# Graph attention layer, then thirty residual feed-forward passes over node chunks

A Trainium2 kernel in raw Bass, and a series of changes to it. Each change is traced through the code, then its result is given.

The first half projects the nodes, runs a segmented softmax over the edges in 124 steps and leaves running sums in `sums` and per-node rows in `haug`. The second half joins, for each node tile, a row gathered from `sums` by Pool into `S` with a row loaded from `haug` by SP into `own`, adds the result to `X` and normalises it into `Hs`. It then makes 750 chunk visits, in which ACT does `tanh` and `silu`, Pool does `add` and `root`, PE does `product`, and DVE does `stats`, `moments` and `affine`; SP turns the far chunks by DMA transpose. The later parts' gather and join work is dealt out to fixed steps of that chunk loop by `PLANS`. Each engine runs its own queue, and only counted semaphores such as `s_scaled`, `s_joined`, `s_own[b]`, `s_tanh` and `s_aff` order the rings and slots between queues.

## The inputs

The reference program's inputs, by name, type and shape:

~~~text
x: float32 [6250, 256]
src: int32 [206250]
dst: int32 [206250]
L0_gnn_W: float32 [256, 256]
L0_gnn_att_src: float32 [4, 64]
L0_gnn_att_dst: float32 [4, 64]
L0_gnn_bias: float32 [256]
L0_ffn_ln_w: float32 [256]
L0_ffn_ln_b: float32 [256]
L0_ffn_W: float32 [256, 256]
L0_ffn_b: float32 [256]
~~~

## The kernel

This version passes the check below. Parts that the changes do not touch are left out, as marked.

~~~python
import itertools
import concourse.bass as bass
from concourse import mybir
from contextlib import ExitStack
F32 = mybir.dt.float32
I32 = mybir.dt.int32
I16 = mybir.dt.int16
U32 = mybir.dt.uint32
U16 = mybir.dt.uint16
BF16 = mybir.dt.bfloat16
ALU = mybir.AluOpType
ACT = mybir.ActivationFunctionType
AX = mybir.AxisListType
N, C, H, HID = 6250, 256, 4, 64
E_IN = 206250
P = 128
NT = -(-N // P)
NODES = P * NT
FULL = N // NT
REST = N - FULL * NT
assert FULL == P - 1
HR = HID + 1
SUMS = H * HR
ROW = SUMS + H
T = 13
STEPS = 124
CW = T * STEPS
EPAD = P * CW
E_LAST = E_IN - (P - 1) * CW
assert 0 < E_LAST <= CW
R = 4
TURNS = STEPS // R
assert TURNS * R == STEPS
L = T + 1
FLY = 6
LATE = STEPS - 5
SB = 403
NSB = EPAD // SB
assert NSB * SB == EPAD and NSB == 4 * P and CW == 4 * SB
NS = NT + 1
BATCH = [0, 2, 5, *range(10, NS + 1, 5)]
assert BATCH[-1] == NS
RL = 14
QT = 7
NQ = NT // QT
assert NQ * QT == NT
NEG = -1.0e30
SLOPE = 0.2
EPS = 1e-5
PAD_DST = 8191
ITERS = 30
CH = 2
NC = -(-NT // CH)
SHORT = NT - (NC - 1) * CH
assert CH == 2 and SHORT == 1
FT = [0, 4, 8, 14, 21, 28, 35, 42, NT]
NF = len(FT) - 1
FRONT = 3
JOIN = FT[FRONT] // CH
assert FT[FRONT] == CH * JOIN
OWN_ACT = [2, 2, 3]
assert all(b - a == QT for a, b in zip(FT[FRONT:], FT[FRONT + 1:]))
HS = 100.0
class Plan:
    def __init__(self, fetch, pace, below, share, norm, own, scale, step, mean, root, ready, every):
        n = QT
        self.at = dict(fetch=(fetch, pace, n), below=(below, 1, 1), share=(share, 1, 1), norm=(norm, 1, 1), own=(own, step, n),
                       scale=(scale, step, n), join=(scale + 1, step, n), both=(scale + 2, step, n),
                       spread=(scale + 3, step, n), mean=(mean, 1, 1), root=(root, 1, 1), ready=(ready, every, n))
    def last(self, stage):
        first, every, count = self.at[stage]
        return first + every * (count - 1)
PLANS = {FRONT: Plan(-QT, 1, 3, 9, 7, 13, 9, 3, 32, 37, 39, 1)}
for b in range(FRONT + 1, NF):
    q = 24 + 80 * (b - FRONT - 1)
    PLANS[b] = Plan(q, 8, q + 54, q + 62, q + 63, q + 70, q + 70, 11, q + 141, q + 148, q + 151, 3)
def due(q, stage):
    for b, plan in PLANS.items():
        first, every, count = plan.at[stage]
        i = q.n - first
        if 0 <= i < every * count and i % every == 0:
            return b, i // every
    return None
# ... lines 84 to 92 left out
ALL = ITERS * NC
FAR0, EARLY = 42, 48
ROUND, APART, WIDE, THIRD = FT[FRONT - 1] // CH, JOIN, 10, 4
FAVOUR = 8
# ... lines 97 to 106 left out
ORDER = passes()
SEEN = {}
FORMER = []
# ... lines 110 to 114 left out
FAR = [q >= FAR0 and q % 3 != 2 and j != NC - 1 for q, j in enumerate(ORDER)]
def tally(marks):
    return list(itertools.accumulate(int(m) for m in marks))
def ring_tally(marks, ring):
    seen, of = [0] * ring, []
    for q, m in enumerate(marks):
        seen[q % ring] += int(m)
        of.append(seen[q % ring])
    return of
NEARS = tally(not f for f in FAR)
FARS = tally(FAR)
SENT = ring_tally(FAR, RT)
TURNED = ring_tally(FAR, RX)
ROOTS = [q + 1 if q < FAR0 else FAR0 + (q - FAR0) // G3 + 1 for q in range(ALL)]
BEHIND = 2
def lag(*lags):
    return lambda n: lags[n >= LONG]
LONG = FAR0 + 9
SILU, SPLIT, COPYING, PRODUCT, ROOTING, LEAD, AFFINE = lag(1, 2), lag(2, 3), lag(3, 4), lag(4, 4), lag(3, 3), lag(-3, -3), lag(2, 2)
DONE = {q + BEHIND + 2: j for j, q in SEEN.items()}
FINISHED = {DONE[d]: n + 1 for n, d in enumerate(sorted(DONE))}
SPACED = 3
def stores():
    at, free = {}, 0
    for q, j in sorted((q, j) for j, q in SEEN.items()):
        step = q + BEHIND + 6
        if q < ALL - WIDE:
            step = max(step, free)
            free = step + SPACED
        at[step] = j
    assert len(at) == NC
    return at
STORES = stores()
class At:
    def __init__(self, n):
        self.n = n
        self.runs = 0 <= n < ALL
        if self.runs:
            self.j, self.far = ORDER[n], FAR[n]
            self.w = SHORT if self.j == NC - 1 else CH
            self.u, self.v, self.t, self.x = n % RX, n % RV, n % RT, NEARS[n] % 2
    def late(self, lag):
        return [At(q) for q in range(self.n - 6, self.n + 6) if 0 <= q < ALL and q + lag(q) == self.n]
    def on(self, d):
        return At(self.n + d)
class Chain:
    def __init__(self, eng, sem):
        self.eng, self.sem, self.base, self.n, self.reg = eng, sem, 0, 0, 0
    def add(self, ins):
        self.n += 1
        return ins.then_inc(self.sem, 1)
    def mark(self):
        return self.base + self.n
    def wait(self, mark=None):
        self.eng.wait_ge(self.sem, self.reg + (self.mark() if mark is None else mark))
def turns(eng, count, body, chain=None, written=1):
    for i in range(written):
        start = chain.n if chain else 0
# ... lines 173 to 182 left out
    if chain:
        assert chain.n == per
        chain.base, chain.n, chain.reg = chain.base + per * (count - written), 0, 0
def back(i, u, lag, ring):
    turns_back = (max(lag - u, 0) + ring - 1) // ring
    if isinstance(i, int) and i < turns_back:
        return None
    return i - turns_back, u - lag + turns_back * ring
def schedule(stages, ring):
    def body(i):
        for u in range(ring):
            for stage, lag in stages:
                at = back(i, u, lag, ring)
                if at:
                    stage(*at)
    return body
def drain(stages, ring, steps):
    for extra in range(max(lag for _, lag in stages)):
        for stage, lag in stages:
            if lag > extra:
                k = steps + extra - lag
                stage(k // ring, k % ring)
def part_tiles(b):
    return b * QT, (b + 1) * QT
def wait_count(eng, sem, count):
    if isinstance(count, int) and count <= 0:
        return
    eng.wait_ge(sem, count)
def node_rows(ap, t0, t1):
    pieces = []
# ... lines 213 to 218 left out
def build(nc, x, src, dst, gW, att_src, att_dst, gbias, ln_w, ln_b, fW, fb, out):
    dram = dict(
        srcp=nc.dram_tensor("srcp", (EPAD,), U32).ap(),
        dstp=nc.dram_tensor("dstp", (NSB, SB), I16).ap(),
        haug=nc.dram_tensor("haug", (NODES, ROW), F32).ap(),
        adn=nc.dram_tensor("adn", (NODES, 2 * H), F32).ap(),
        adz=nc.dram_tensor("adz", (EPAD + NODES, H), F32).ap(),
        sums=nc.dram_tensor("sums", (EPAD + 1, ROW), F32).ap(),
    )
    with ExitStack() as ctx:
        sb = lambda name, shape, dt=F32: ctx.enter_context(nc.sbuf_tensor(name, shape, dt))
        sem = lambda name: ctx.enter_context(nc.semaphore(name))
        res = dict(
            ident=sb("ident", [P, P]),
            ones=sb("ones", [P, P]),
            X=sb("X", [P, NT, C]),
# ... lines 235 to 246 left out
            WT=sb("WT", [P, 2, C]),
# ... lines 248 to 251 left out
        with nc.Block() as block:
            @block.sync
            def _(sp):
                attend[0](sp)
                iterate[0](sp)
            @block.gpsimd
            def _(pool):
                attend[1](pool)
                iterate[1](pool)
            @block.scalar
            def _(act):
                attend[2](act)
                iterate[2](act)
            @block.vector
            def _(dve):
                attend[3](dve)
                iterate[3](dve)
            @block.tensor
            def _(pe):
                attend[4](pe)
                iterate[4](pe)
def attention(nc, sem, res, dram, x, src, dst, gW, att_src, att_dst, gbias, ln_w, ln_b, fW, fb):
# ... lines 274 to 278 left out
    WID = ROW + 2 * H
    ZR = (EPAD + NODES) // P
    assert ZR * P == EPAD + NODES
    with ExitStack() as ctx:
        sb = lambda name, shape, dt=F32: ctx.enter_context(nc.sbuf_tensor(name, shape, dt))
        KEEP = sb("KEEP", [P, CW])
        ZC = sb("ZC", [P, CW])
        AD = sb("AD", [P, H, CW])
        junk = ZC[:, 0:CW // 2].bitcast(BF16)
        G = sb("G", [P, R, T, ROW])
        assert R == 4
        early = G[:, 0:2, :, :].rearrange("p r t f -> p (r t f)")
        HROW = 2 * QT * ROW
        assert HROW + RL * SB // 2 <= 2 * T * ROW
        hrow = early[:, 0:HROW].rearrange("p (a t f) -> p a t f", a=2, t=QT)
        LR = early[:, HROW:HROW + RL * SB // 2].bitcast(I16).rearrange("p (a c) -> p a c", a=RL)
# ... lines 295 to 313 left out
        JB = 3
# ... lines 315 to 323 left out
        RS = sb("RS", [P, 2, H, HR, T])
        flat, flat1 = (RS[:, n, :, :, :].rearrange("p h f t -> p (h f t)") for n in range(2))
        assert CW + JB * 512 // 2 + 4 * P + C <= SUMS * T
        D = flat1[:, 0:CW].bitcast(I32)
# ... lines 328 to 360 left out
        psum = ctx.enter_context(nc.psum_tensor("psum", [P, 8 * 512], F32))
        bank = [psum[:, i * 512:(i + 1) * 512] for i in range(8)]
        HB = 4
# ... lines 364 to 435 left out
        def by_head(ap):
            return ap.rearrange("p (h l) -> p h l", l=L)
        def gathered(eng, k):
            for q in range(FLY):
                eng.wait_ge(s_g[q], 16 * (((k + 1) * T - q + FLY - 1) // FLY))
        def sync_prepare(sp):
            sp.wait_ge(s_dpad, 1)
# ... lines 443 to 469 left out
        def load_idx(sp, turn):
            if turn >= 2:
                gathered(sp, (turn - 1) * R - 1)
            sp.dma_start(idx[:, turn % 2, :],
                         srcp.rearrange("(p c) -> p c", c=CW)[:, turn * R * T:(turn + 1) * R * T]).then_inc(s_idx[turn % 2], 16)
# ... lines 475 to 481 left out
        def scalar_prepare(act):
# ... lines 483 to 491 left out
            def count_blocks(i):
                if i >= JB:
                    act.wait_ge(s_sign, i - JB + 1)
                nc.scalar.activation(junk1[:, i % JB, :], ps_last[:, :], ACT.Sign, bias=nid_half[:, i:i + 1], scale=-1.0,
                                     accum_out=sign1[:, i:i + 1]).then_inc(s_sign, 1)
            def copy_x(t):
                act.wait_ge(s_xt, t + 1)
                if t >= 2:
                    act.wait_ge(s_h, t - 1)
                nc.scalar.activation(xT[:, t % 2, :, :], ps_xt[t % 2][:, 0:C].rearrange("p (k n) -> p k n", k=2),
                                     ACT.Copy).then_inc(s_xtc, 1)
            def logits(t):
                act.wait_ge(s_h, t + 1)
                act.wait_ge(s_rstd, t + 1)
                nc.scalar.activation(adsum[:, t, :], ps_h[t % HB][:, ROW:WID], ACT.Copy, scale=rstd[:, t:t + 1]).then_inc(s_adsum, 1)
            act.wait_ge(s_iota, 1)
            nc.scalar.activation(decay[:, 0, 0:1], ones[:, 0:1], ACT.Sign)
# ... lines 509 to 521 left out
            def resets(k):
                u = k % R
                return nc.scalar.activation(by_head(reset[:, u, 0:H * L])[:, :, 1:L],
                                            ZC[:, k * T:(k + 1) * T].unsqueeze(1).to_broadcast([P, H, T]), ACT.Copy)
            def keeps(k):
                wait_count(act, s_sums, H * (k - 1))
                nc.scalar.activation(keep[:, k % 2, :, 1:T], KEEP[:, k * T + 1:(k + 1) * T].unsqueeze(1).to_broadcast([P, HR, T - 1]),
                                     ACT.Copy)
# ... lines 530 to 562 left out
        def gpsimd_prepare(pool):
# ... lines 564 to 579 left out
            def find_row(i):
# ... lines 581 to 586 left out
                pool.indirect_dma_start(out=LR[:, i % RL, :], out_offset=None, in_=dstp[:, :],
                                        in_offset=bass.IndirectOffsetOnAxis(ap=cidx[:, i:i + 1], axis=0),
                                        ).then_inc(s_lr[i % RL], 16)
            def root(b):
                t0, t1 = b * QT, (b + 1) * QT
                pool.wait_ge(s_stats, b + 1)
                ch.wait()
                g.tensor_tensor(rstd[:, t0:t1], ve[:, t0:t1], half_neg[:, t0:t1], ALU.pow).then_inc(s_rstd, QT)
            for i in range(NS):
                find_row(i)
# ... lines 597 to 626 left out
        def vector_prepare(dve):
# ... lines 628 to 673 left out
            def count_edges(i):
# ... lines 675 to 677 left out
                v.tensor_scalar(junk2[:, i % JB, :], LR[:, i % RL, :], nid[:, i:i + 1], 0.0, ALU.is_lt, ALU.add,
                                accum_out=cnt2[:, i:i + 1]).then_inc(s_cnt2, 1)
            def stats(t):
                b = t // QT
                if t % QT == 0:
                    dve.wait_ge(s_x[b], 48 if t < REST else 32)
                ins = v.bn_stats(bst[:, t, :], X[:, t, :])
                if t % QT == QT - 1:
                    ch.add(ins)
                    ch.wait()
                    t0, t1 = b * QT, (b + 1) * QT
                    for t in range(t0, t1):
                        last = v.bn_aggr(mv[:, t, :], bst[:, t, :])
                    ch.add(last)
                    ch.wait()
                    v.tensor_scalar(ve[:, t0:t1], mv[:, t0:t1, 1], EPS, None, ALU.add).then_inc(s_stats, 1)
# ... lines 694 to 707 left out
            LAG = 40
# ... lines 709 to 776 left out
        def vector_attend(dve):
# ... lines 778 to 808 left out
            def below_max(k):
                u = k % R
                ch.wait(max(done["bm"], done["msg"]))
                v.tensor_tensor(el[:, k % 2, :], lz[:, u, :], bm[:, u, :], ALU.subtract).then_inc(s_el, 1)
                v.tensor_copy(by_head(lz[:, (u + 1) % R, :])[:, :, 0:1], by_head(bm[:, u, :])[:, :, T:L])
# ... lines 814 to 837 left out
            for k in range(STEPS):
# ... lines 839 to 847 left out
                if k >= LATE:
                    carry_in(k)
                    for h in range(H):
                        sums_of(k, h)
        def tensor_prepare(pe):
            mm = nc.tensor.matmul
            pe.wait_ge(s_iota, 1)
            pe.wait_ge(s_lastd, 1)
            mm(ps_last[:, :], ones[:, :], lastd[:, :, :].rearrange("p j q -> p (j q)"), start=True, stop=True).then_inc(s_lastbc, 1)
            pe.wait_ge(s_w2, 1)
            for k in range(2):
                last = mm(ps_b[:, 0:WID], ones[:, :], W2[:, k, :], start=(k == 0), stop=(k == 1))
            last.then_inc(s_colsum, 1)
            def transposes(t):
                if t % QT == 0:
                    pe.wait_ge(s_x[t // QT], 48 if t < REST else 32)
                if t >= 2:
                    pe.wait_ge(s_xtc, t - 1)
                for k in range(2):
                    last = nc.tensor.transpose(ps_xt[t % 2][:, k * P:(k + 1) * P], X[:, t, k * P:(k + 1) * P], ident[:, :])
                last.then_inc(s_xt, 1)
            def project(t):
                pe.wait_ge(s_xtc, t + 1)
                if t >= HB:
                    pe.wait_ge(s_hrow, t - HB + 1)
                for k in range(2):
                    last = mm(ps_h[t % HB][:, 0:WID], xT[:, t % 2, k, :], W2c[:, k, :], start=(k == 0), stop=(k == 1))
                last.then_inc(s_h, 1)
            for t in range(NT + 1):
                if t < NT:
                    transposes(t)
                if t == 1:
                    pe.wait_ge(s_center, 1)
                if t:
                    project(t - 1)
            pe.wait_ge(s_center, 2)
            pe.wait_ge(s_xtc, NT)
            for a in range(2):
                for k in range(2):
# ... lines 887 to 899 left out
        def scalar_fix(act):
# ... lines 901 to 905 left out
            nc.scalar.activation(escale, ediff, ACT.Exp).then_inc(s_escale, 1)
        def tensor_fix(pe):
            pe.wait_ge(s_tdiag, 1)
            nc.tensor.matmul(ps_trow, ones[:, :], tdiag.rearrange("p h q -> p (h q)"), start=True, stop=True).then_inc(s_trow, 1)
            pe.wait_ge(s_tw, 1)
            for h in range(H):
                last = nc.tensor.transpose(ps_twT[:, h * P:(h + 1) * P], tw[:, h, :], ident[:, :])
            last.then_inc(s_twT, 1)
            pe.wait_ge(s_twc, 1)
            for h in range(H):
                last = nc.tensor.matmul(ps_tsum[:, h * HR:(h + 1) * HR], twT[:, h, :], tail[:, h * HR:(h + 1) * HR],
# ... lines 917 to 954 left out
        def gpsimd(pool):
            gpsimd_prepare(pool)
            gpsimd_attend(pool)
            gpsimd_fix(pool)
        def scalar(act):
            scalar_prepare(act)
            act.wait_ge(s_init, 2)
            scalar_attend(act)
            scalar_fix(act)
        def vector(dve):
            vector_prepare(dve)
            vector_attend(dve)
            vector_fix(dve)
        def tensor(pe):
            tensor_prepare(pe)
            tensor_fix(pe)
        return sync, gpsimd, scalar, vector, tensor, s_merged
def scan_ffn(nc, sem, res, dram, out, s_merged):
# ... lines 973 to 975 left out
    with ExitStack() as ctx:
        sb = lambda name, shape, dt=F32: ctx.enter_context(nc.sbuf_tensor(name, shape, dt))
        Hs = sb("Hs", [P, NT, C])
        own = sb("own", [P, 2, QT, ROW])
        S = sb("S", [P, 2, QT, ROW])
        th, h1, hs = (sb(n, [P, RT, CH * C]) for n in ("th", "h1", "hs"))
        h2, h2T = (sb(n, [P, RX, CH * C]) for n in ("h2", "h2T"))
        turned = nc.dram_tensor("turned", (RX, P, 2 * CH * C), U16).ap()
# ... lines 984 to 992 left out
        psum = ctx.enter_context(nc.psum_tensor("ps", [P, 8 * 512], F32))
# ... lines 994 to 1006 left out
        s_weighted = sem("s_weighted")
        s_joined = sem("s_joined")
        s_taken = sem("s_taken")
        s_scaled = sem("s_scaled")
        s_agg = sem("s_agg")
        s_added = sem("s_added")
        s_x1var = sem("s_x1var")
        s_x1root = sem("s_x1root")
        s_norm = sem("s_norm")
        s_aff = sem("s_aff")
        s_tanh = sem("s_tanh")
        s_add = sem("s_add")
        s_silu = sem("s_silu")
        s_ve = sem("s_ve")
        s_r = sem("s_r")
        s_xp = sem("s_xp")
        s_h2T = sem("s_h2T")
        s_prod = sem("s_prod")
        s_dffn = sem("s_dffn")
        s_bn = sem("s_bn")
        s_pffn = sem("s_pffn")
        s_split = sem("s_split")
        s_sent = [sem(f"s_sent{n}") for n in range(RT)]
        s_turned = [sem(f"s_turned{n}") for n in range(RX)]
        s_fin = sem("s_fin")
        s_out = sem("s_out")
        FIRST, MID, LAST = 0, 1, 2
        def chunk_rows(ap, j, w):
            return ap[:, j * CH:j * CH + w, :].rearrange("p a c -> p (a c)")
        def iterate(step, after):
            for q in range(ALL + after):
                step(At(q))
        def pieces(b):
            n = FT[b + 1] - FT[b]
            if b == FRONT - 1:
                return [(0, QT - n // 2, 0, n // 2), (1, QT - n // 2, n // 2, n)]
            if b == FRONT:
                return [(0, 0, 0, FT[1]), (1, 0, FT[1], n)]
            return [(b % 2, 0, 0, n)]
        def tiles_before(b):
            return QT * (b - FRONT)
        def sync(sp):
            def own_rows(b):
                t0, t1 = FT[b:b + 2]
                sp.dma_start(own[:, b % 2, 0:t1 - t0, :], haug.rearrange("(p i) c -> p i c", i=NT)[:, t0:t1, :]).then_inc(s_own[b], 16)
            def send(q):
                sp.wait_ge(s_split, FARS[q.n])
                wait_count(sp, s_turned[q.u], 16 * (TURNED[q.n] - 1))
                sp.dma_start(turned[q.u, :, :], hs[:, q.t, :].bitcast(U16)).then_inc(s_sent[q.t], 16)
            def turn(q):
                sp.wait_ge(s_sent[q.t], 16 * SENT[q.n])
                wait_count(sp, s_prod, q.n + 1 - RX)
                sp.dma_start_transpose(h2T[:, q.u, :].bitcast(U16).rearrange("p (b n) -> p b n", n=2 * P),
                                       turned[q.u, :, :].rearrange("p (l c) -> (p l) c", l=2)).then_inc(s_turned[q.u], 16)
            parts = [0]
            def store(j):
                sp.wait_ge(s_fin, FINISHED[j])
                for p0, p1, t0, t1, rows in node_rows(out, j * CH, min((j + 1) * CH, NT)):
                    sp.dma_start(rows, X[p0:p1, t0:t1, :]).then_inc(s_out, 16)
                    parts[0] += 1
            sp.wait_ge(s_merged, 16)
            for b in range(FRONT + 2):
                if b == 2:
                    sp.wait_ge(s_scaled, 1)
                if b > 2:
                    sp.wait_ge(s_agg, b - 2)
                own_rows(b)
            def own_row(b, i):
                t = FT[b] + i
                sp.wait_ge(s_joined, tiles_before(b - 2) + i + 1)
                sp.dma_start(own[:, b % 2, i, :], haug.rearrange("(p i) c -> p i c", i=NT)[:, t, :]).then_inc(s_own[b], 16)
            loads = {}
            for b in range(FRONT + 2, NF):
                first, every, count = PLANS[b - 2].at["join"]
                for i in range(count):
                    loads[first + every * i + 4] = b, i
            def step(p):
                if p.runs and p.far:
                    send(p)
                q = p.on(-1)
                if q.runs and q.far:
                    turn(q)
                if p.n in loads:
                    own_row(*loads[p.n])
                if p.n in STORES:
                    store(STORES[p.n])
            iterate(step, BEHIND + 7)
            sp.wait_ge(s_out, 16 * parts[0])
        def gpsimd(pool):
            pool.wait_ge(s_merged, 16)
            ch = Chain(pool, s_pffn)
            g = nc.gpsimd
            def end_row(b, i):
                t = FT[b] + i
                wait_count(pool, s_S[t % FLY], 16 * (t // FLY))
                if b == FRONT and i in (0, FT[1]):
                    pool.wait_ge(s_scaled, 1 if i == 0 else 2)
                if b == FRONT + 1 and i == 0:
                    pool.wait_ge(s_scaled, FRONT)
                if b == FRONT + 1 and i < FT[1]:
                    pool.wait_ge(s_weighted, i + 1)
                if i == 0 and b >= FRONT + 2:
                    pool.wait_ge(s_weighted, tiles_before(b - 1))
                n, slot, first, _ = next(piece for piece in pieces(b) if piece[2] <= i < piece[3])
                pool.indirect_dma_start(out=S[:, n, slot + i - first, :], out_offset=None, in_=sums[:, :],
                                        in_offset=bass.IndirectOffsetOnAxis(ap=end_idx[:, t:t + 1], axis=0),
                                        ).then_inc(s_S[t % FLY], 16)
            def roots(b):
                t0, t1 = FT[b:b + 2]
                pool.wait_ge(s_x1var, b + 1)
                ch.add(g.tensor_tensor(rstd[:, t0:t1], ve[:, t0:t1], half_neg[:, t0:t1], ALU.pow))
                ch.wait()
                g.tensor_tensor(nmr[:, t0:t1], rstd[:, t0:t1], nmean[:, t0:t1], ALU.mult).then_inc(s_x1root, 1)
            def own_tile(b, i):
                if i == 0:
                    pool.wait_ge(s_own[b], 16 if b < FRONT + 2 else 16 * QT)
                    pool.wait_ge(s_part, b + 1)
                o = own[:, b % 2, i, 0:SUMS].rearrange("p (h f) -> p h f", h=H)[:, :, 0:HID]
                g.tensor_tensor(o, o, part[:, b % 2, 1, i, :].unsqueeze(2).to_broadcast([P, H, HID]), ALU.mult).then_inc(s_ownt, 1)
            def add(q):
                pool.wait_ge(s_tanh, q.n + 1)
                wait_count(pool, s_silu, q.n + 1 - RT)
                pool.nop(nofuse=True)
                n = q.w * C
                g.tensor_tensor(h1[:, q.t, 0:n], chunk_rows(Hs, q.j, q.w), th[:, q.t, 0:n], ALU.add).then_inc(s_add, 1)
            def root(q, count):
                last = q.n + count - 1
                pool.wait_ge(s_ve, last + 1)
                wait_count(pool, s_aff, last + 1 - RV)
                of = slice(q.v, q.v + count)
                g.tensor_tensor(rs[:, of, :], cmv[:, of, :, 1], half_neg[:, 0:count * CH].rearrange("p (a c) -> p a c", c=CH),
                                ALU.pow).then_inc(s_r, 1)
            for b in range(FRONT):
                for i in range(FT[b + 1] - FT[b]):
                    end_row(b, i)
            roots(0)
            end_row(FRONT, 0)
            end_row(FRONT, 1)
            add(At(0))
            add(At(1))
            end_row(FRONT, 2)
            end_row(FRONT, 3)
            roots(1)
            root(At(0), 1)
            root(At(1), 1)
            add(At(2))
            add(At(3))
            roots(2)
            end_row(FRONT, 4)
            end_row(FRONT, 5)
            end_row(FRONT, 6)
            root(At(2), 1)
            root(At(3), 1)
            add(At(4))
            def step(p):
                if p.n < 5:
                    return
                if due(p, "fetch"):
                    end_row(*due(p, "fetch"))
                if due(p, "root"):
                    roots(due(p, "root")[0])
                if p.runs:
                    add(p)
                if due(p, "own"):
                    own_tile(*due(p, "own"))
                for q in p.late(ROOTING):
                    if 4 <= q.n < FAR0:
                        root(q, 1)
                    if q.n >= FAR0 and q.n % G3 == G3 - 1:
                        root(q.on(1 - G3), G3)
            iterate(step, 4)
        def scalar(act):
            def shares(b):
                act.wait_ge(s_below, b + 1)
                n = FT[b + 1] - FT[b]
                nc.scalar.activation(share[:, b % 2, :, 0:n, :], apart[:, b % 2, :, 0:n, :], ACT.Tanh, scale=0.5).then_inc(s_share, 1)
            def own_tile(b, i):
                if i == 0:
                    act.wait_ge(s_own[b], 16)
                    act.wait_ge(s_part, b + 1)
                for h in range(H):
                    o = own[:, b % 2, i, h * HR:h * HR + HID]
                    last = nc.scalar.activation(o, o, ACT.Copy, scale=part[:, b % 2, 1, i, h:h + 1])
                return last
            def normalise(b, i):
                t = FT[b] + i
                if i == 0:
                    act.wait_ge(s_x1root, b + 1)
                last = nc.scalar.activation(Hs[:, t, :], X[:, t, :], ACT.Identity,
                                            scale=rstd[:, t:t + 1], bias=nmr[:, t:t + 1])
                if t % CH or t == NT - 1:
                    last.then_inc(s_norm, 1)
            def front_own(b):
                for i in range(OWN_ACT[b]):
                    last = own_tile(b, i)
                last.then_inc(s_ownw, 1)
            def front_rows(b, chunk):
                for i in range(CH * chunk, CH * (chunk + 1)):
                    normalise(b, i)
            def silu(q):
                n = q.w * C
                act.wait_ge(s_add, q.n + 1)
                wait_count(act, s_ve, q.n + 1 - RX)
                if q.n >= RX:
                    before = q.n - RX
                    if FAR[before]:
                        act.wait_ge(s_split, FARS[before])
                    else:
                        act.wait_ge(s_xp, NEARS[before])
                nc.scalar.activation(h2[:, q.u, 0:n], h1[:, q.t, 0:n], ACT.Silu, scale=1.0 / HS).then_inc(s_silu, 1)
            def copy_t(q):
                n = q.w * C
                act.wait_ge(s_xp, NEARS[q.n])
                wait_count(act, s_prod, q.n + 1 - RX)
                nc.scalar.activation(h2T[:, q.u, 0:n], ps_x[q.x][:, 0:n], ACT.Copy).then_inc(s_h2T, 1)
            def split(q):
                act.wait_ge(s_silu, q.n + 1)
                wait_count(act, s_sent[q.t], 16 * (SENT[q.n] - 1))
                nc.scalar.activation(hs[:, q.t, :].bitcast(U16).rearrange("p (l c) -> p l c", l=2),
                                     h2[:, q.u, :].bitcast(U16).rearrange("p (c l) -> p l c", l=2), ACT.Copy).then_inc(s_split, 1)
            def tanh(q):
                n = q.w * C
                if FORMER[q.n] is None:
                    act.wait_ge(s_norm, q.j + 1)
                else:
                    act.wait_ge(s_aff, FORMER[q.n] + 1)
                wait_count(act, s_add, q.n + 1 - RT)
                act.nop(nofuse=True)
                nc.scalar.activation(th[:, q.t, 0:n], chunk_rows(Hs, q.j, q.w), ACT.Tanh, scale=1.0 / HS).then_inc(s_tanh, 1)
            act.wait_ge(s_merged, 16)
            nc.scalar.activation(spare[:, :], half_neg[:, 0:1], ACT.Silu)
            shares(0)
            front_own(0)
# ... lines 1240 to 1261 left out
            def step(p):
                if p.n <= 4:
                    return
                if due(p, "share"):
                    shares(due(p, "share")[0])
                if THIRD <= p.n < THIRD + JOIN - ROUND:
                    front_rows(FRONT - 1, p.n - THIRD)
                if due(p, "ready"):
                    normalise(*due(p, "ready"))
                if p.runs:
                    tanh(p)
                for q in p.late(SPLIT):
                    if q.far:
                        split(q)
                for q in p.late(SILU):
                    if q.n >= 4:
                        silu(q)
                for q in p.late(COPYING):
                    if q.n >= 4 and not q.far:
                        copy_t(q)
            iterate(step, 4)
        def vector(dve):
            dve.wait_ge(s_merged, 16)
            ch = Chain(dve, s_dffn)
            v = nc.vector
            ch.add(v.memset(cst[:, :, :, 6:8], 0.0))
            ch.add(v.memset(cst[:, :, :, 8:9], C * EPS))
            ch.wait()
            def shares(b):
                t0, t1 = FT[b:b + 2]
                i, n = b % 2, t1 - t0
                for q in range(FLY):
                    dve.wait_ge(s_S[q], 16 * ((t1 - q + FLY - 1) // FLY))
                for m, slot, i0, i1 in pieces(b):
                    gathered, alone = S[:, m, slot:slot + i1 - i0, SUMS:ROW], eself[:, t0 + i0:t0 + i1, :]
                    v.tensor_tensor(apart[:, i, 0, i0:i1, :], gathered, alone, ALU.subtract)
                    last = v.tensor_tensor(apart[:, i, 1, i0:i1, :], alone, gathered, ALU.subtract)
                last.then_inc(s_below, 1)
# ... lines 1300 to 1318 left out
            def tile_heads(ap, width):
                return ap[:, :, 0:H * width].rearrange("p t (h f) -> p t h f", h=H)[:, :, :, 0:HID]
            def weighted(to, rows, b, a, i0, i1):
                return v.tensor_tensor(tile_heads(to, HID if a == 0 else HR), tile_heads(rows, HR),
                                       part[:, b % 2, a, i0:i1, :].unsqueeze(3).to_broadcast([P, i1 - i0, H, HID]), ALU.mult)
            def gathered(b):
                for m, slot, i0, i1 in pieces(b):
                    last = weighted(Hs[:, FT[b] + i0:FT[b] + i1, :], S[:, m, slot:slot + i1 - i0, :], b, 0, i0, i1)
                return last
            def gathered_tile(b, i):
                n, slot, first, _ = next(piece for piece in pieces(b) if piece[2] <= i < piece[3])
                return v.tensor_tensor(ps_m.rearrange("p (h f) -> p h f", h=H), S[:, n, slot + i - first, 0:SUMS].rearrange("p (h f) -> p h f", h=H)[:, :, 0:HID],
                                       ps_part[:, b % 2, i, :].unsqueeze(2).to_broadcast([P, H, HID]), ALU.mult)
            def joined(b, i):
                to = ps_m.rearrange("p (h f) -> p h f", h=H)
                return v.tensor_tensor(to, to, own[:, b % 2, i, 0:SUMS].rearrange("p (h f) -> p h f", h=H)[:, :, 0:HID], ALU.add)
            def own_rows(b, i0, i1):
                o = own[:, b % 2, i0:i1, :]
                return weighted(o, o, b, 1, i0, i1)
            def added(b, i0, i1, agg):
                xs = X[:, FT[b] + i0:FT[b] + i1, :].rearrange("p t c -> p (t c)")
                return v.scalar_tensor_tensor(out=xs, in0=agg, scalar=0.0, in1=xs, op0=ALU.max, op1=ALU.add)
# ... lines 1341 to 1347 left out
            def spread(b, i):
                return v.bn_stats(bst[:, FT[b] + i, :], X[:, FT[b] + i, :])
# ... lines 1350 to 1357 left out
            def all_joined(b):
                n = FT[b + 1] - FT[b]
                dve.wait_ge(s_part, b + 1)
                dve.wait_ge(s_own[b], 16)
                ch.add(own_rows(b, OWN_ACT[b], n))
                ch.wait()
# ... lines 1364 to 1369 left out
            def all_added(b):
# ... lines 1371 to 1374 left out
                else:
                    dve.wait_ge(s_agg, b)
                    agg = ps_sum[b]
                added(b, 0, n, agg).then_inc(s_added, 1)
                dve.wait_ge(s_added, b + 1)
                for i in range(n):
                    last = spread(b, i)
# ... lines 1382 to 1384 left out
            def all_weighted(b):
                n = FT[b + 1] - FT[b]
                dve.wait_ge(s_part, b + 1)
                ch.add(gathered(b))
                dve.wait_ge(s_own[b], 16)
                own_rows(b, OWN_ACT[b], n).then_inc(s_scaled, 1)
            at = {}
            def later_part(q):
                if due(q, "below"):
                    shares(due(q, "below")[0])
                if due(q, "norm"):
                    norms(due(q, "norm")[0])
                if due(q, "scale"):
                    b, i = due(q, "scale")
                    if i == 0:
                        dve.wait_ge(s_part, b + 1)
                    gathered_tile(b, i).then_inc(s_weighted, 1)
                if due(q, "join"):
                    b, i = due(q, "join")
                    n = tiles_before(b) + i
                    dve.wait_ge(s_weighted, n + 1)
                    dve.wait_ge(s_ownt, n + 1)
                    joined(b, i).then_inc(s_joined, 1)
                if due(q, "both"):
                    b, i = due(q, "both")
                    n = tiles_before(b) + i
                    dve.wait_ge(s_joined, n + 1)
                    added(b, i, i + 1, ps_m).then_inc(s_taken, 1)
                if due(q, "spread"):
                    b, i = due(q, "spread")
                    dve.wait_ge(s_taken, tiles_before(b) + i + 1)
                    ch.add(spread(b, i))
                    at[b, "spread"] = ch.mark()
                if due(q, "mean"):
                    b = due(q, "mean")[0]
                    ch.wait(at[b, "spread"])
                    means(b)
            def stats(q):
                dve.wait_ge(s_silu, q.n + 1)
                wait_count(dve, s_ve, q.n + 1 - RV)
                for a in range(q.w):
                    last = v.bn_stats(cst[:, q.v, a, 0:6], h2[:, q.u, a * C:(a + 1) * C])
                last.then_inc(s_bn, 1)
            def moments(q):
                dve.wait_ge(s_bn, q.n + 1)
                if q.n >= RV:
                    dve.wait_ge(s_r, ROOTS[q.n - RV])
                dve.nop(nofuse=True)
                for a in range(q.w):
                    last = v.bn_aggr(cmv[:, q.v, a, :], cst[:, q.v, a, :])
                last.then_inc(s_ve, 1)
            def affine(q, a):
                if a == 0:
                    dve.wait_ge(s_prod, q.n + 1)
                    dve.wait_ge(s_r, ROOTS[q.n])
                if a >= q.w:
                    return
                ins = v.scalar_tensor_tensor(out=Hs[:, q.j * CH + a, :], in0=ps_g[q.u][:, a * C:(a + 1) * C],
                                             scalar=rs[:, q.v, a:a + 1], in1=b100[:, :], op0=ALU.mult, op1=ALU.add)
                if a == q.w - 1:
                    ins.then_inc(s_aff, 1)
            def final(j):
                w = SHORT if j == NC - 1 else CH
                dve.wait_ge(s_aff, SEEN[j] + 1)
                v.scalar_tensor_tensor(out=chunk_rows(X, j, w), in0=chunk_rows(Hs, j, w), scalar=1.0 / HS,
                                       in1=chunk_rows(X, j, w), op0=ALU.mult, op1=ALU.add).then_inc(s_fin, 1)
            def spread_of(q):
                stats(q)
                moments(q)
            shares(0)
            norms(0)
# ... lines 1456 to 1464 left out
            spread_of(At(0))
            spread_of(At(1))
            all_added(2)
            spread_of(At(2))
            spread_of(At(3))
            def step(p):
                later_part(p)
                leads = [q for q in p.late(LEAD) if q.n >= 4]
                lags = [p] if p.n < FAR0 else [q for q in p.late(AFFINE) if q.n >= FAR0]
                for q in leads:
                    stats(q)
                for q in lags:
                    affine(q, 0)
                for q in leads:
                    moments(q)
                for q in lags:
                    affine(q, 1)
                if p.n in DONE:
                    final(DONE[p.n])
            iterate(step, BEHIND + 2)
        def tensor(pe):
            def heads(ap, width):
                return ap[:, 0:H * width].rearrange("p (h f) -> p h f", h=H)[:, :, 0:HID]
            def add_own(b):
                pe.wait_ge(s_scaled, b + 1)
                pe.wait_ge(s_ownw, b + 1)
                for j in range(FT[b + 1] - FT[b]):
                    to = heads(ps_sum[b][:, j * C:(j + 1) * C], HID)
                    nc.tensor.matmul(to, ident[:, :], heads(Hs[:, FT[b] + j, :], HID), start=True, stop=False)
                    last = nc.tensor.matmul(to, ident[:, :], heads(own[:, b % 2, j, :], HR), start=False, stop=True)
                last.then_inc(s_agg, 1)
            def transposes(q):
                pe.wait_ge(s_silu, q.n + 1)
                wait_count(pe, s_h2T, NEARS[q.n] - 2)
                for n in range(q.w * 2):
                    last = nc.tensor.transpose(ps_x[q.x][:, n * P:(n + 1) * P], h2[:, q.u, n * P:(n + 1) * P], ident[:, :])
                last.then_inc(s_xp, 1)
            def product(q):
                if q.n in (1, 2):
                    pe.wait_ge(s_added, q.n + 1)
                if q.far:
                    pe.wait_ge(s_turned[q.u], 16 * TURNED[q.n])
                else:
                    pe.wait_ge(s_h2T, NEARS[q.n])
                wait_count(pe, s_aff, q.n + 1 - RX)
                for a in range(q.w):
                    for k in range(2):
                        last = nc.tensor.matmul(ps_g[q.u][:, a * C:(a + 1) * C], h2T[:, q.u, (a * 2 + k) * P:(a * 2 + k + 1) * P],
                                                WT[:, k, :], start=(k == 0), stop=(k == 1))
                last.then_inc(s_prod, 1)
            add_own(1)
            transposes(At(0))
            transposes(At(1))
            add_own(2)
            product(At(0))
            product(At(1))
            transposes(At(2))
            transposes(At(3))
            product(At(2))
            product(At(3))
            def step(p):
                if 3 < p.n < ALL and not p.far:
                    transposes(p)
                if 3 + 2 < p.n < FAR0 + 2:
                    product(p.on(-2))
                for q in p.late(PRODUCT):
                    if q.n >= FAR0:
                        product(q)
            iterate(step, 5)
        return sync, gpsimd, scalar, vector, tensor
def kernel(x, src, dst, L0_gnn_W, L0_gnn_att_src, L0_gnn_att_dst, L0_gnn_bias,
           L0_ffn_ln_w, L0_ffn_ln_b, L0_ffn_W, L0_ffn_b):
    import numpy as np
    import concourse.bacc as bacc
    from concourse.bass_utils import run_bass_kernel_spmd
    arrays = {
        "x": x, "src": src, "dst": dst, "gnn_W": L0_gnn_W, "att_src": L0_gnn_att_src,
        "att_dst": L0_gnn_att_dst, "gnn_bias": L0_gnn_bias, "ln_w": L0_ffn_ln_w, "ln_b": L0_ffn_ln_b,
        "ffn_W": L0_ffn_W, "ffn_b": L0_ffn_b,
    }
    arrays = {n: np.ascontiguousarray(a) for n, a in arrays.items()}
    arrays["src"] = arrays["src"].view(np.uint32)
    nc = bacc.Bacc("TRN2", target_bir_lowering=False, num_devices=1)
    args = [nc.dram_tensor(n, a.shape, mybir.dt.from_np(a.dtype), kind="ExternalInput").ap() for n, a in arrays.items()]
    out = nc.dram_tensor("out", (N, C), F32, kind="ExternalOutput").ap()
    build(nc, *args, out)
    return run_bass_kernel_spmd(nc, [arrays], core_ids=[0]).results[0]["out"]
~~~

## The check

Each version is built for the chip and then run in the instruction-level simulator with its race detector on. The run must end, and the outputs must be finite and agree with the reference within bounds. A version can fail by a data race (a PSUM bank conflict among them), a semaphore race, a deadlock, NaN or inf, wrong values, a read of memory that it has not written, or a refusal by the build. The simulator fills memory that was never written with NaN and refuses most reads of bytes that still belong to an earlier tile.

## Change 1, to the kernel above

~~~diff
--- before.py
+++ after.py
@@ -126,11 +126,7 @@
 SENT = ring_tally(FAR, RT)
 TURNED = ring_tally(FAR, RX)
 ROOTS = [q + 1 if q < FAR0 else FAR0 + (q - FAR0) // G3 + 1 for q in range(ALL)]
-BEHIND = 2
-def lag(*lags):
-    return lambda n: lags[n >= LONG]
-LONG = FAR0 + 9
-SILU, SPLIT, COPYING, PRODUCT, ROOTING, LEAD, AFFINE = lag(1, 2), lag(2, 3), lag(3, 4), lag(4, 4), lag(3, 3), lag(-3, -3), lag(2, 2)
+AHEAD, BEHIND = 3, 2
 DONE = {q + BEHIND + 2: j for j, q in SEEN.items()}
 FINISHED = {DONE[d]: n + 1 for n, d in enumerate(sorted(DONE))}
 SPACED = 3
@@ -153,8 +149,6 @@
             self.j, self.far = ORDER[n], FAR[n]
             self.w = SHORT if self.j == NC - 1 else CH
             self.u, self.v, self.t, self.x = n % RX, n % RV, n % RT, NEARS[n] % 2
-    def late(self, lag):
-        return [At(q) for q in range(self.n - 6, self.n + 6) if 0 <= q < ALL and q + lag(q) == self.n]
     def on(self, d):
         return At(self.n + d)
 class Chain:
@@ -1040,8 +1034,6 @@
             n = FT[b + 1] - FT[b]
             if b == FRONT - 1:
                 return [(0, QT - n // 2, 0, n // 2), (1, QT - n // 2, n // 2, n)]
-            if b == FRONT:
-                return [(0, 0, 0, FT[1]), (1, 0, FT[1], n)]
             return [(b % 2, 0, 0, n)]
         def tiles_before(b):
             return QT * (b - FRONT)
@@ -1119,7 +1111,7 @@
                 g.tensor_tensor(nmr[:, t0:t1], rstd[:, t0:t1], nmean[:, t0:t1], ALU.mult).then_inc(s_x1root, 1)
             def own_tile(b, i):
                 if i == 0:
-                    pool.wait_ge(s_own[b], 16 if b < FRONT + 2 else 16 * QT)
+                    pool.wait_ge(s_own[b], 16)
                     pool.wait_ge(s_part, b + 1)
                 o = own[:, b % 2, i, 0:SUMS].rearrange("p (h f) -> p h f", h=H)[:, :, 0:HID]
                 g.tensor_tensor(o, o, part[:, b % 2, 1, i, :].unsqueeze(2).to_broadcast([P, H, HID]), ALU.mult).then_inc(s_ownt, 1)
@@ -1169,12 +1161,12 @@
                     add(p)
                 if due(p, "own"):
                     own_tile(*due(p, "own"))
-                for q in p.late(ROOTING):
-                    if 4 <= q.n < FAR0:
-                        root(q, 1)
-                    if q.n >= FAR0 and q.n % G3 == G3 - 1:
-                        root(q.on(1 - G3), G3)
-            iterate(step, 4)
+                q = p.on(-3)
+                if 4 <= q.n < FAR0:
+                    root(q, 1)
+                if q.n >= FAR0 and q.n % G3 == G3 - 1:
+                    root(q.on(1 - G3), G3)
+            iterate(step, 3)
         def scalar(act):
             def shares(b):
                 act.wait_ge(s_below, b + 1)
@@ -1270,16 +1262,16 @@
                     normalise(*due(p, "ready"))
                 if p.runs:
                     tanh(p)
-                for q in p.late(SPLIT):
-                    if q.far:
-                        split(q)
-                for q in p.late(SILU):
-                    if q.n >= 4:
-                        silu(q)
-                for q in p.late(COPYING):
-                    if q.n >= 4 and not q.far:
-                        copy_t(q)
-            iterate(step, 4)
+                q = p.on(-2)
+                if q.runs and q.far:
+                    split(q)
+                q = p.on(-1)
+                if q.n > 3 and q.runs:
+                    silu(q)
+                q = p.on(-3)
+                if 3 < q.n < ALL and not q.far:
+                    copy_t(q)
+            iterate(step, 3)
         def vector(dve):
             dve.wait_ge(s_merged, 16)
             ch = Chain(dve, s_dffn)
@@ -1468,17 +1460,19 @@
             spread_of(At(2))
             spread_of(At(3))
             def step(p):
+                lead = p.on(AHEAD)
                 later_part(p)
-                leads = [q for q in p.late(LEAD) if q.n >= 4]
-                lags = [p] if p.n < FAR0 else [q for q in p.late(AFFINE) if q.n >= FAR0]
-                for q in leads:
-                    stats(q)
-                for q in lags:
-                    affine(q, 0)
-                for q in leads:
-                    moments(q)
-                for q in lags:
-                    affine(q, 1)
+                leads = 3 < lead.n < ALL
+                lag = p if p.n < FAR0 else p.on(-BEHIND)
+                lags = p.n < FAR0 or FAR0 <= lag.n < ALL
+                if leads:
+                    stats(lead)
+                if lags:
+                    affine(lag, 0)
+                if leads:
+                    moments(lead)
+                if lags:
+                    affine(lag, 1)
                 if p.n in DONE:
                     final(DONE[p.n])
             iterate(step, BEHIND + 2)
@@ -1527,10 +1521,9 @@
                     transposes(p)
                 if 3 + 2 < p.n < FAR0 + 2:
                     product(p.on(-2))
-                for q in p.late(PRODUCT):
-                    if q.n >= FAR0:
-                        product(q)
-            iterate(step, 5)
+                if p.n >= FAR0 + 4:
+                    product(p.on(-4))
+            iterate(step, 4)
         return sync, gpsimd, scalar, vector, tensor
 def kernel(x, src, dst, L0_gnn_W, L0_gnn_att_src, L0_gnn_att_dst, L0_gnn_bias,
            L0_ffn_ln_w, L0_ffn_ln_b, L0_ffn_W, L0_ffn_b):
~~~

This change fixes each stage's offset in the chunk pipeline, gives part `FRONT` one slot of `S` instead of two pieces, and makes the Pool `own_tile` always wait for 16 on `s_own[b]`. Two things are to be checked: whether `end_row(FRONT, i)` writes `S` rows only after their earlier readers finish, and whether `s_own[b]` at 16 covers every row that `own_tile` reads.

`S` has two slots of seven rows. By `[(b % 2, 0, 0, n)]` part 1 holds `S[:, 1, 0:4]`, and part 2 holds rows 4 to 6 of both slots. Part 3 now also gets `(1, 0, 0, 7)`. `end_row(FRONT, 0)` waits for `s_scaled` at 1. `add_own(b)` waits for `b + 1` before reading part b's weighted rows, so 1 stands for part 0; part 1's `all_weighted` makes it 2 only after `gathered(1)` has read `S[:, 1, 0:4]`. The one other engine wait shortly before, in `roots(0)`, is `s_x1var` at 1, also part 0. Pool's DMA thus writes row 0 of slot 1 unordered against DVE's reads of part 1. Tiles 4 to 6 fall on part 2's rows of that slot, but go out behind `roots(2)`, whose `s_x1var` at 3 stands for part 2.

For `s_own[b]`, the seven `own_row` loads of parts 5 to 7 end at SP steps 32, 165 and 245, and `own_tile` starts at Pool steps 174, 254 and 334. Far `send` DMAs on the same 16 engines complete in between, so those rows have landed. The race on `S` decides.

Verdict: it fails with a data race.

Result: the version failed with a data race.

~~~text
RaceCondition: Single-core race (core 0)
WRITE(S) without proper synchronization with prior op READ(S) which is DVE instruction #2561, but this WRITE is only synchronized with DVE instructions through #2559. The current op is SDMA packets on SWDGE queue 0 (qPoolDynamic) engines 0,1,2,3,4,5,6,7,8,9,10,11,12,13,14,15 (#1728 on engine 0).
Prior Instruction I-30502 : DVE TensorTensor wait:S[s_dffn]>=10 out=[dt.float32@den_set+28:[[56, 128], [1, 16]]] in=[dt.float32@S_set+1912:[[3696, 128], [264, 4], [65, 4]], dt.float32@share_set+56:[[112, 128], [1, 16]]] op=AluOpType.mult  update:S[s_dffn]++1
[cut]
~~~

## Change 2, to the kernel above

~~~diff
--- before.py
+++ after.py
@@ -1119,7 +1119,7 @@
                 g.tensor_tensor(nmr[:, t0:t1], rstd[:, t0:t1], nmean[:, t0:t1], ALU.mult).then_inc(s_x1root, 1)
             def own_tile(b, i):
                 if i == 0:
-                    pool.wait_ge(s_own[b], 16 if b < FRONT + 2 else 16 * QT)
+                    pool.wait_ge(s_own[b], 16)
                     pool.wait_ge(s_part, b + 1)
                 o = own[:, b % 2, i, 0:SUMS].rearrange("p (h f) -> p h f", h=H)[:, :, 0:HID]
                 g.tensor_tensor(o, o, part[:, b % 2, 1, i, :].unsqueeze(2).to_broadcast([P, H, HID]), ALU.mult).then_inc(s_ownt, 1)
~~~

This change makes the Pool `own_tile` wait for 16 on `s_own[b]` in every part, where later parts waited for `16 * QT`. Two things are to be checked: whether every `own_row` load of a part has landed before `own_tile` touches that row of `own`, and whether `s_own[b]` reaches 16 only through completion of row 0's load.

For parts 5 to 7 `loads` puts the `own_row` DMAs at SP steps 14 to 32, 99 to 165 and 179 to 245; `own_tile(b, 0)` comes at Pool steps 174, 254 and 334. In Pool step n, `add` first waits for `tanh(n)`. ACT, a strict FIFO, has then passed `silu(n-3)`, which waits for `moments` at most eight chunks back, since each `ps_g[q.u]` fills one of eight banks. DVE issues `moments(n-11)` behind `affine(n-16)`, so every far `product` through n-16 is done, and with it that chunk's `send`. Some such send follows the last load on SP. Loads and sends have 128 partitions and use all 16 engines; by the Trainium skill's DMA page an engine's semaphore write lands after all its earlier writes. All seven rows are therefore in.

Only those seven loads raise `s_own[b]`, 16 each. Since they share it, 16 can be a mix of two rows' increments, so the count alone does not name row 0. But all 112 have arrived before `own_tile`, so the wait carries no order that the reads lack.

Verdict: it passes the check.

Result: the version passed the check.

## Change 3, on top of change 2

~~~diff
--- before.py
+++ after.py
@@ -126,11 +126,7 @@
 SENT = ring_tally(FAR, RT)
 TURNED = ring_tally(FAR, RX)
 ROOTS = [q + 1 if q < FAR0 else FAR0 + (q - FAR0) // G3 + 1 for q in range(ALL)]
-BEHIND = 2
-def lag(*lags):
-    return lambda n: lags[n >= LONG]
-LONG = FAR0 + 9
-SILU, SPLIT, COPYING, PRODUCT, ROOTING, LEAD, AFFINE = lag(1, 2), lag(2, 3), lag(3, 4), lag(4, 4), lag(3, 3), lag(-3, -3), lag(2, 2)
+AHEAD, BEHIND = 3, 2
 DONE = {q + BEHIND + 2: j for j, q in SEEN.items()}
 FINISHED = {DONE[d]: n + 1 for n, d in enumerate(sorted(DONE))}
 SPACED = 3
@@ -153,8 +149,6 @@
             self.j, self.far = ORDER[n], FAR[n]
             self.w = SHORT if self.j == NC - 1 else CH
             self.u, self.v, self.t, self.x = n % RX, n % RV, n % RT, NEARS[n] % 2
-    def late(self, lag):
-        return [At(q) for q in range(self.n - 6, self.n + 6) if 0 <= q < ALL and q + lag(q) == self.n]
     def on(self, d):
         return At(self.n + d)
 class Chain:
@@ -1071,23 +1065,17 @@
                 if b > 2:
                     sp.wait_ge(s_agg, b - 2)
                 own_rows(b)
-            def own_row(b, i):
-                t = FT[b] + i
-                sp.wait_ge(s_joined, tiles_before(b - 2) + i + 1)
-                sp.dma_start(own[:, b % 2, i, :], haug.rearrange("(p i) c -> p i c", i=NT)[:, t, :]).then_inc(s_own[b], 16)
-            loads = {}
-            for b in range(FRONT + 2, NF):
-                first, every, count = PLANS[b - 2].at["join"]
-                for i in range(count):
-                    loads[first + every * i + 4] = b, i
+            loads = {PLANS[b - 2].last("join") + 4: b for b in range(FRONT + 2, NF)}
             def step(p):
+                if p.n in loads:
+                    b = loads[p.n]
+                    sp.wait_ge(s_joined, tiles_before(b - 1))
+                    own_rows(b)
                 if p.runs and p.far:
                     send(p)
                 q = p.on(-1)
                 if q.runs and q.far:
                     turn(q)
-                if p.n in loads:
-                    own_row(*loads[p.n])
                 if p.n in STORES:
                     store(STORES[p.n])
             iterate(step, BEHIND + 7)
@@ -1169,12 +1157,12 @@
                     add(p)
                 if due(p, "own"):
                     own_tile(*due(p, "own"))
-                for q in p.late(ROOTING):
-                    if 4 <= q.n < FAR0:
-                        root(q, 1)
-                    if q.n >= FAR0 and q.n % G3 == G3 - 1:
-                        root(q.on(1 - G3), G3)
-            iterate(step, 4)
+                q = p.on(-3)
+                if 4 <= q.n < FAR0:
+                    root(q, 1)
+                if q.n >= FAR0 and q.n % G3 == G3 - 1:
+                    root(q.on(1 - G3), G3)
+            iterate(step, 3)
         def scalar(act):
             def shares(b):
                 act.wait_ge(s_below, b + 1)
@@ -1270,16 +1258,16 @@
                     normalise(*due(p, "ready"))
                 if p.runs:
                     tanh(p)
-                for q in p.late(SPLIT):
-                    if q.far:
-                        split(q)
-                for q in p.late(SILU):
-                    if q.n >= 4:
-                        silu(q)
-                for q in p.late(COPYING):
-                    if q.n >= 4 and not q.far:
-                        copy_t(q)
-            iterate(step, 4)
+                q = p.on(-2)
+                if q.runs and q.far:
+                    split(q)
+                q = p.on(-1)
+                if q.n > 3 and q.runs:
+                    silu(q)
+                q = p.on(-3)
+                if 3 < q.n < ALL and not q.far:
+                    copy_t(q)
+            iterate(step, 3)
         def vector(dve):
             dve.wait_ge(s_merged, 16)
             ch = Chain(dve, s_dffn)
@@ -1468,17 +1456,19 @@
             spread_of(At(2))
             spread_of(At(3))
             def step(p):
+                lead = p.on(AHEAD)
                 later_part(p)
-                leads = [q for q in p.late(LEAD) if q.n >= 4]
-                lags = [p] if p.n < FAR0 else [q for q in p.late(AFFINE) if q.n >= FAR0]
-                for q in leads:
-                    stats(q)
-                for q in lags:
-                    affine(q, 0)
-                for q in leads:
-                    moments(q)
-                for q in lags:
-                    affine(q, 1)
+                leads = 3 < lead.n < ALL
+                lag = p if p.n < FAR0 else p.on(-BEHIND)
+                lags = p.n < FAR0 or FAR0 <= lag.n < ALL
+                if leads:
+                    stats(lead)
+                if lags:
+                    affine(lag, 0)
+                if leads:
+                    moments(lead)
+                if lags:
+                    affine(lag, 1)
                 if p.n in DONE:
                     final(DONE[p.n])
             iterate(step, BEHIND + 2)
@@ -1527,10 +1517,9 @@
                     transposes(p)
                 if 3 + 2 < p.n < FAR0 + 2:
                     product(p.on(-2))
-                for q in p.late(PRODUCT):
-                    if q.n >= FAR0:
-                        product(q)
-            iterate(step, 5)
+                if p.n >= FAR0 + 4:
+                    product(p.on(-4))
+            iterate(step, 4)
         return sync, gpsimd, scalar, vector, tensor
 def kernel(x, src, dst, L0_gnn_W, L0_gnn_att_src, L0_gnn_att_dst, L0_gnn_bias,
            L0_ffn_ln_w, L0_ffn_ln_b, L0_ffn_W, L0_ffn_b):
~~~

This change loads each later part of `own` with a single `own_rows` DMA instead of one DMA per tile, and replaces the `late` lags with fixed step offsets. Two things are to be checked: whether the `s_joined` and `s_own[b]` waits cover all reuse and all reads of `own`, and whether the fixed offsets run every chunk once without a circular wait between engines.

`loads` now holds SP steps 32, 165 and 245 for parts 5, 6 and 7. Each waits for `tiles_before(b - 1)` on `s_joined`: 7, 14 and 21. `joined` adds one per tile in DVE order and follows `own_tile` through `s_ownt`, so all seven rows of part `b - 2`, the previous user of slot `b % 2`, are read. One `own_rows` DMA then adds 16 to `s_own[b]`, so 16 means all rows landed.

`stats` takes chunks 4 to 749; `affine` takes 0 to 41, then 42 to 749 in steps 44 to 751; `product(p.on(-4))` runs from 42 to 749. The three-step tails carry `root`, `split`, `silu` and `copy_t` to 749. On ACT a chunk passes `tanh`, `silu`, then `split` or `copy_t` at offsets 0, 1, 2 or 3, never ahead of its input.

SP step 165 holds `send(165)` until `joined(4, 6)` in DVE step 161. DVE has then asked for no `silu` past `silu(163)`, in ACT step 164, which needs older sends. Step 32 precedes all sends. 245 is a near chunk, and the `turn(244)` held in that step serves `product(244)`, which DVE first asks for in step 246, after `joined(5, 6)` in step 241. No circle forms.

Verdict: it passes the check.

Result: the version passed the check.

## Change 4, to the kernel above

~~~diff
--- before.py
+++ after.py
@@ -130,7 +130,11 @@
 def lag(*lags):
     return lambda n: lags[n >= LONG]
 LONG = FAR0 + 9
+VECADD = lag(-5, -5)
 SILU, SPLIT, COPYING, PRODUCT, ROOTING, LEAD, AFFINE = lag(1, 2), lag(2, 3), lag(3, 4), lag(4, 4), lag(3, 3), lag(-3, -3), lag(2, 2)
+BUSY = [q > 90 and any(first <= q < first + every * count and (q - first) % every == 0 for first, every, count in (plan.at["fetch"] for plan in PLANS.values())) for q in range(ALL)]
+BYPOOL = tally(not busy for busy in BUSY)
+BYVEC = tally(BUSY)
 DONE = {q + BEHIND + 2: j for j, q in SEEN.items()}
 FINISHED = {DONE[d]: n + 1 for n, d in enumerate(sorted(DONE))}
 SPACED = 3
@@ -1013,9 +1017,11 @@
         s_x1var = sem("s_x1var")
         s_x1root = sem("s_x1root")
         s_norm = sem("s_norm")
+        s_ready = sem("s_ready")
         s_aff = sem("s_aff")
         s_tanh = sem("s_tanh")
         s_add = sem("s_add")
+        s_vadd = sem("s_vadd")
         s_silu = sem("s_silu")
         s_ve = sem("s_ve")
         s_r = sem("s_r")
@@ -1031,6 +1037,12 @@
         s_fin = sem("s_fin")
         s_out = sem("s_out")
         FIRST, MID, LAST = 0, 1, 2
+        def wait_added(eng, n):
+            if n >= 0:
+                if BUSY[n]:
+                    eng.wait_ge(s_vadd, BYVEC[n])
+                else:
+                    eng.wait_ge(s_add, BYPOOL[n])
         def chunk_rows(ap, j, w):
             return ap[:, j * CH:j * CH + w, :].rearrange("p a c -> p (a c)")
         def iterate(step, after):
@@ -1165,7 +1177,7 @@
                     end_row(*due(p, "fetch"))
                 if due(p, "root"):
                     roots(due(p, "root")[0])
-                if p.runs:
+                if p.runs and not BUSY[p.n]:
                     add(p)
                 if due(p, "own"):
                     own_tile(*due(p, "own"))
@@ -1205,7 +1217,7 @@
                     normalise(b, i)
             def silu(q):
                 n = q.w * C
-                act.wait_ge(s_add, q.n + 1)
+                wait_added(act, q.n)
                 wait_count(act, s_ve, q.n + 1 - RX)
                 if q.n >= RX:
                     before = q.n - RX
@@ -1227,10 +1239,13 @@
             def tanh(q):
                 n = q.w * C
                 if FORMER[q.n] is None:
-                    act.wait_ge(s_norm, q.j + 1)
+                    if q.j < JOIN:
+                        act.wait_ge(s_norm, q.j + 1)
+                    else:
+                        act.wait_ge(s_ready, q.j - JOIN + 1)
                 else:
                     act.wait_ge(s_aff, FORMER[q.n] + 1)
-                wait_count(act, s_add, q.n + 1 - RT)
+                wait_added(act, q.n - RT)
                 act.nop(nofuse=True)
                 nc.scalar.activation(th[:, q.t, 0:n], chunk_rows(Hs, q.j, q.w), ACT.Tanh, scale=1.0 / HS).then_inc(s_tanh, 1)
             act.wait_ge(s_merged, 16)
@@ -1266,8 +1281,6 @@
                     shares(due(p, "share")[0])
                 if THIRD <= p.n < THIRD + JOIN - ROUND:
                     front_rows(FRONT - 1, p.n - THIRD)
-                if due(p, "ready"):
-                    normalise(*due(p, "ready"))
                 if p.runs:
                     tanh(p)
                 for q in p.late(SPLIT):
@@ -1443,6 +1456,19 @@
                                              scalar=rs[:, q.v, a:a + 1], in1=b100[:, :], op0=ALU.mult, op1=ALU.add)
                 if a == q.w - 1:
                     ins.then_inc(s_aff, 1)
+            def normalise(b, i):
+                t = FT[b] + i
+                if i == 0:
+                    dve.wait_ge(s_x1root, b + 1)
+                last = v.tensor_scalar(Hs[:, t, :], X[:, t, :], rstd[:, t:t + 1], nmr[:, t:t + 1], ALU.mult, ALU.add)
+                if t % CH or t == NT - 1:
+                    last.then_inc(s_ready, 1)
+            def add(q):
+                dve.wait_ge(s_tanh, q.n + 1)
+                wait_count(dve, s_silu, q.n + 1 - RT)
+                dve.nop(nofuse=True)
+                n = q.w * C
+                v.tensor_tensor(h1[:, q.t, 0:n], chunk_rows(Hs, q.j, q.w), th[:, q.t, 0:n], ALU.add).then_inc(s_vadd, 1)
             def final(j):
                 w = SHORT if j == NC - 1 else CH
                 dve.wait_ge(s_aff, SEEN[j] + 1)
@@ -1468,6 +1494,8 @@
             spread_of(At(2))
             spread_of(At(3))
             def step(p):
+                if due(p.on(6), "ready"):
+                    normalise(*due(p.on(6), "ready"))
                 later_part(p)
                 leads = [q for q in p.late(LEAD) if q.n >= 4]
                 lags = [p] if p.n < FAR0 else [q for q in p.late(AFFINE) if q.n >= FAR0]
@@ -1479,6 +1507,9 @@
                     moments(q)
                 for q in lags:
                     affine(q, 1)
+                for q in p.late(VECADD):
+                    if BUSY[q.n]:
+                        add(q)
                 if p.n in DONE:
                     final(DONE[p.n])
             iterate(step, BEHIND + 2)
~~~

This change moves the later parts' `normalise` from the scalar to the vector queue under `s_ready`, and moves `add` there under `s_vadd` at steps marked `BUSY`. Two things are to be checked: whether `wait_added` and the `s_ready` count name exactly the writes that `silu` and `tanh` need, and whether the vector queue's early `normalise` and `add` never wait on work queued behind them.

`BUSY` marks 21 chunks: 104 to 152, 184 to 232 and 264 to 312, in eights. Pool skips them and DVE takes them; `late` scans to n + 5, so offset -5 is found. `BYPOOL` and `BYVEC` count the two kinds separately, so `wait_added(act, n)` names chunk n's own `add`, both for `silu` and for the `th` slot that a later `tanh` reuses. `s_ready` rises at odd tiles 15 to 47 and at 48, 18 times, and `q.j - JOIN + 1` runs 1 to 18 for chunks 7 to 24.

`add(q)` stands in DVE step q-5 behind `stats(q-2)`. That waits for `silu(q-2)`, which ACT, a strict FIFO, issues after `tanh(q)`, so the tanh is already done, as is `silu(q-RT)` for any ring `RT` of two or more. `normalise(b, 0)` stands at DVE steps 33 and 169 for parts 3 and 4, behind their `mean` steps 32 and 165. Pool's `roots` at 37 and 172 need `add` through 36 and 171. Their tanhs precede `silu(35)` and `silu(171)`, already awaited by `stats` in steps 32 and 168. Parts 5 to 7 repeat this 80 steps apart. In the other direction, a tanh in ACT step n that first needs a tile had its `normalise` on ACT by step n; DVE's now heads step n-6 or an earlier one, and no `stats` or `add` there asks for that tanh before step n-5. So no wait looks behind itself.

Verdict: it passes the check.

Result: the version passed the check.

## Change 5, on top of change 3

~~~diff
--- before.py
+++ after.py
@@ -1107,7 +1107,7 @@
                 g.tensor_tensor(nmr[:, t0:t1], rstd[:, t0:t1], nmean[:, t0:t1], ALU.mult).then_inc(s_x1root, 1)
             def own_tile(b, i):
                 if i == 0:
-                    pool.wait_ge(s_own[b], 16)
+                    pool.wait_ge(s_own[b], 16 if b < FRONT + 2 else 16 * QT)
                     pool.wait_ge(s_part, b + 1)
                 o = own[:, b % 2, i, 0:SUMS].rearrange("p (h f) -> p h f", h=H)[:, :, 0:HID]
                 g.tensor_tensor(o, o, part[:, b % 2, 1, i, :].unsqueeze(2).to_broadcast([P, H, HID]), ALU.mult).then_inc(s_ownt, 1)
@@ -1125,15 +1125,15 @@
                 g.tensor_tensor(rs[:, of, :], cmv[:, of, :, 1], half_neg[:, 0:count * CH].rearrange("p (a c) -> p a c", c=CH),
                                 ALU.pow).then_inc(s_r, 1)
             for b in range(FRONT):
-                for i in range(FT[b + 1] - FT[b]):
+                for i in range(4):
                     end_row(b, i)
             roots(0)
-            end_row(FRONT, 0)
-            end_row(FRONT, 1)
+            end_row(FRONT - 1, 4)
+            end_row(FRONT - 1, 5)
             add(At(0))
             add(At(1))
-            end_row(FRONT, 2)
-            end_row(FRONT, 3)
+            for i in range(5):
+                end_row(FRONT, i)
             roots(1)
             root(At(0), 1)
             root(At(1), 1)
~~~

This change makes the Pool `own_tile` wait for `16 * QT` on `s_own[b]` in later parts and reorders the opening `end_row` calls around `roots(0)` and `roots(1)`. Two things are to be checked: whether the opening calls fetch each tile exactly once, as the `s_S` counts assume, and whether the DMAs into `own` raise `s_own[b]` to the count that `own_tile` awaits.

The first loop now issues tiles 0 to 3 of each front part, and `end_row(FRONT - 1, 4)` and its successor complete part 2. `for i in range(5)` then issues tiles 0 to 4 of part 3, while the unchanged lines after `roots(2)` still issue 4, 5 and 6. Tile 4, t = 14 + 4 = 18, goes out twice. Both calls write `S[:, 1, 0]`, and both wait for `16 * (t // FLY)` = 48 on `s_S[0]`, the sum of tiles 0, 6 and 12. Nothing makes the second wait for the first's 64, and the Trainium skill's DMA page says one queue does not order two DMAs' writes. They race. The bytes are equal, but the extra 16 also lets `shares(4)` see its 80 on `s_S[0]` before tile 24 has landed.

`own_rows(b)` adds 16 once to `s_own[b]` in parts 5 to 7, while `own_tile` now asks for `16 * QT` = 112. Pool would stop there for good at step 174. The doubled fetch stands before the step loop on the same queue, so the race is met first.

Verdict: it fails with a data race.

Result: the version failed with a data race.

~~~text
RaceCondition: Single-core race (core 0)
WRITE(S) without proper synchronization with prior op WRITE(S) that updates s_S0 to 64, but this WRITE only waited on s_S0 >= 48. Both are SDMA packets (numbered per (queue, engine) ring, over the whole run, in the order their producers registered them): prior is packets on SWDGE queue 0 (qPoolDynamic) engines 0,1,2,3,4,5,6,7,8,9,10,11,12,13,14,15 (#1732 on engine 0); current is packets on SWDGE queue 0 (qPoolDynamic) engines 0,1,2,3,4,5,6,7,8,9,10,11,12,13,14,15 (#1733 on engine 0): same ring (engine 0), but no packet from #1732 up to (not including) #1733 carries DMB or WB, and a bit on the  [cut]
[cut]
~~~
